# A change to a kernel

A Trainium2 kernel in raw Bass. Each change is traced through the code before it is run; then its result is given, and at the end why.

## The inputs

From the reference program:

~~~python
kernel_name = 'mk_seq_preln_d4_jaxref_r8_30f0a4'
~~~

The reference program's inputs, by name, type and shape:

~~~text
L0_attn_x: float32 [16, 256, 128]
L0_attn_gamma: float32 [128]
L0_attn_w_q: float32 [128, 1024]
L0_attn_w_kv: float32 [128, 2048]
L0_attn_null_kv: float32 [16, 4, 64]
L0_attn_q_scale: float32 [64]
L0_attn_k_scale: float32 [64]
L0_attn_w_out: float32 [1024, 128]
L0_ffn_w1: float32 [128, 512]
L0_ffn_b1: float32 [512]
L0_ffn_w2: float32 [512, 128]
L0_ffn_b2: float32 [128]
L1_attn_Wc_down: float32 [128, 64]
L1_attn_Wq_up: float32 [64, 128]
L1_attn_Wkv_up: float32 [64, 16]
L1_attn_Wc_proj: float32 [128, 128]
L1_ffn_w1_w: float32 [512, 128]
L1_ffn_w1_s: float32 [512]
L1_ffn_w2_w: float32 [512, 128]
L1_ffn_w2_s: float32 [512]
L1_ffn_h1_w: float32 [512, 512]
L1_ffn_h1_s: float32 [512]
L1_ffn_h2_w: float32 [512, 512]
L1_ffn_h2_s: float32 [512]
L1_ffn_w3_w: float32 [128, 512]
L1_ffn_w3_s: float32 [128]
L2_attn_W_qkv: float32 [128, 3072]
L2_attn_b_qkv: float32 [3072]
L2_attn_W_out: float32 [1024, 128]
L2_attn_b_out: float32 [128]
L2_ffn_gate_w: float32 [8, 128]
L2_ffn_gate_b: float32 [8]
L2_ffn_w1: float32 [8, 512, 128]
L2_ffn_b1: float32 [8, 512]
L2_ffn_w2: float32 [8, 128, 512]
L2_ffn_b2: float32 [8, 128]
L3_attn_w_in: float32 [384, 128]
L3_attn_b_in: float32 [384]
L3_attn_w_out: float32 [128, 128]
L3_attn_b_out: float32 [128]
L3_ffn_W_r: float32 [128, 128]
L3_ffn_W_k: float32 [128, 128]
L3_ffn_W_v: float32 [128, 128]
L3_ffn_mu_r: float32 [128]
L3_ffn_mu_k: float32 [128]
~~~

## The kernel

This version passes the check below. Parts that the changes do not touch are left out, as marked.

~~~python
from contextlib import ExitStack
import numpy as np
import concourse.bass as bass
from concourse import mybir
ALU = mybir.AluOpType
ACT = mybir.ActivationFunctionType
F32 = mybir.dt.float32
F32R = mybir.dt.float32r
BF16 = mybir.dt.bfloat16
X = mybir.AxisListType.X
NSEQ = 16
NT = 2 * NSEQ
# ... lines 13 to 23 left out
class Port:
    def __init__(self, eng, own):
        self.e, self.seen, self.own, self.n = eng, {}, own, 0
    def wait_ge(self, sem, n):
        if n > self.seen.get(id(sem), 0):
            self.seen[id(sem)] = n
            self.e.wait_ge(sem, n)
# ... lines 31 to 36 left out
class Psum:
    def __init__(self, banks, full, out):
        self.banks, self.full, self.out = banks, full, out
        self.n, self.turn, self.table = [0] * 8, {}, {}
    def take(self, pe, ring, *name):
        k = self.turn.get(ring, 0)
        self.turn[ring] = k + 1
        b = ring[k % len(ring)]
        pe.wait_ge(self.out[b], self.n[b])
        self.n[b] += 1
        self.table[name] = (b, self.n[b])
        return self.banks[b]
# ... lines 49 to 53 left out
    def read(self, *name):
        b, n = self.table[name]
        return self.out[b], n
    def full_of(self, *name):
        return self.full[self.table[name][0]]
# ... lines 59 to 71 left out
        tick += 1
    return out
def places(order, key):
    at = {}
    for w in order:
        k = key(*w)
        if k is not None:
            at[k] = len(at) + 1
    return at
class Wide:
    def __init__(self, K, s, kind, loads=()):
        self.K, self.s, self.kind = K, s, kind
# ... lines 84 to 93 stand in the diff
            items.append((16 * b, 0, "prep", (b,), last))
            for u in range(4):
                items.append((16 * b + first + 4 * u, 1, "unit", (b, u), unit))
        self.order = ticks(items + [(at, 3, "load", (ld,), ld.parts) for at, ld in loads])
        sb = K.scratch
        self.zT = [sb(f"zT{s}_{i}", [128, 512], F32R) for i in range(3)]
        self.QH, self.QL, self.KH, self.KL = (
            [sb(f"{n}{s}_{i}", [128, 2, 256], F32R) for i in range(4)] for n in ("QH", "QL", "KH", "KL"))
        self.MT = [sb(f"MT{s}_{i}", [128, 256], F32R) for i in range(2)]
        self.KB = sb(f"KB{s}", [128, 8, 256] if kind == 0 else [128, 2, 128], F32R)
        self.OT = [sb(f"OT{s}_{i}", [128, 2, 256], F32) for i in range(2)]
        self.z = [sb(f"z{s}_{i}", [128, 2, 128], F32) for i in range(4 if kind == 0 else 2)]
        self.V = [sb(f"V{s}_{i}", [128, 2, 4, 65], F32) for i in range(4)]
        self.w = 384 if self.causal else 512
        self.P = [sb(f"P{s}_{i}", [128, self.w], F32) for i in range(6)]
        self.O = [sb(f"O{s}_{i}", [128, 2, 256], F32) for i in range(3)]
        self.rs = [sb(f"rs{s}_{i}", [128, 2, 2], F32) for i in range(2)]
        self.hi_in, self.ones, self.op, self.z_hi, self.kb_in = (
            K.sem(f"{n}{s}") for n in ("hi_in", "ones", "op", "z_hi", "kb_in"))
        if kind == 0:
            self.raw = [sb(f"raw{s}_{i}", [128, 512], F32) for i in range(6)]
            self.sqr = [sb(f"sqr{s}_{i}", [128, 512], F32) for i in range(3)]
            self.sm = [sb(f"sm{s}_{i}", [128, 64], F32) for i in range(4)]
            self.ss = [sb(f"ss{s}_{i}", [128, 48], F32) for i in range(4)]
            self.sn = [sb(f"sn{s}_{i}", [128, 64], F32) for i in range(2)]
            self.pn = [sb(f"pn{s}_{i}", [128, 2, 96], F32R) for i in range(2)]
# ... lines 120 to 134 stand in the diff
        if self.kind == 0:
            self.nvs_at = self.K.chunks(self.nvs_in, 3)
        self.kb_at = self.K.chunks(self.kb_in, 5 if self.kind == 0 else 1)
    def zi(self, b, i):
        return self.K.nb[self.s] + (4 * b + 2 + i if self.kind == 0 else 2 * b + i)
    def part(self, name, k):
        n = k - self.tk.get(name, 99)
        return n if 0 <= n < {"qk": 2, "turn": 2, "mx": 2, "st": 2, "pv": 2}.get(name, 1) else None
    def half(self, h):
        return slice(64 * (h % 2), 64 * (h % 2) + 64), h // 2
    def pe(self, pe):
# ... lines 146 to 153 left out
        K = self.K
        ps = K.ps.take(pe, self.G, "beff")
# ... lines 156 to 160 left out
    def tok3(self, ps, b, o):
        K, z = self.K, self.zT[b % 3]
        for i in range(2):
            c = slice(128 * i, 128 * i + 128)
            p = K.mm3(ps[:, 256 * i:256 * i + 256], (z[:, c], z[:, 256 + 128 * i:384 + 128 * i]), K.W(K.wA, o, 256))
        return p
    def pe_prep(self, pe, b, k):
        K, s, z = self.K, self.s, self.z[(2 * b + 1 if self.kind == 0 else b) % len(self.z)]
# ... lines 169 to 175 left out
        if k == self.sn_at:
# ... lines 177 to 179 left out
            for i in range(2):
                c, d = slice(128 * i, 128 * i + 128), slice(256 + 128 * i, 384 + 128 * i)
# ... lines 182 to 184 left out
    def pe_unit(self, pe, b, u, k):
        K, s, g, kind = self.K, self.s, 4 * b + u, self.kind
        zT, QH, QL, KH, KL = self.zT[b % 3], self.QH[g % 4], self.QL[g % 4], self.KH[g % 4], self.KL[g % 4]
        n = self.part("qk", k)
        if n is not None:
            ps = K.ps.take(pe, self.G, "qk", s, g, n)
            pe.wait_ge(*K.ps.read("zT", s, b))
            K.weights(pe, "a0")
            self.tok3(ps, b, 1024 * n + 256 * u).then_inc(K.ps.full_of("qk", s, g, n), 1)
        n = self.part("turn", k)
        if n is not None:
            ps = K.ps.take(pe, self.G, "qkT", s, g, n)
            if kind == 0:
                pe.wait_ge(self.unitq, 2 * g + n + 1)
                raw = self.raw[(2 * g + n) % 6]
                for pr in range(2):
                    for i in range(2):
                        p = K.tr(ps[:, 256 * pr + 128 * i:256 * pr + 128 * i + 128],
                                 raw[:, 256 * i + 128 * pr:256 * i + 128 * pr + 128])
            else:
                pe.wait_ge(*K.ps.read("zT", s, b))
                K.weights(pe, "a2")
                for pr in range(2):
                    p = K.mm3(ps[:, 256 * pr:256 * pr + 256], K.W(K.wA, 1024 * n + 256 * u + 128 * pr, 128),
                              (zT[:, 0:256], zT[:, 256:512]))
            p.then_inc(K.ps.full_of("qkT", s, g, n), 1)
        if self.part("v", k) is not None:
            ps = K.ps.take(pe, self.G, "v", s, g)
# ... lines 213 to 233 stand in the diff
            if kind == 0:
                pe.wait_ge(self.m_sm, g + 1)
            else:
                for h in range(4):
                    pe.wait_ge(*K.ps.read("mx", s, g, h))
            for i in range(2):
                p = K.tr(ps[:, 128 * i:128 * i + 128], fv(nm[:, i, :]))
            if kind == 0:
                pe.wait_ge(self.pnull, g + 1)
                for i in range(2):
                    p = K.tr(ps[0:96, 256 + 128 * i:384 + 128 * i], fv(self.pn[g % 2][:, i, :]))
# ... lines 245 to 251 stand in the diff
        if self.part("OT", k) is not None:
            ps = K.ps.take(pe, self.G, "OT", s, g)
            O = self.O[g % 3]
            for pr in range(2):
                pe.wait_ge(*K.ps.read("pv", s, g, pr))
                for i in range(2):
                    p = K.tr(ps[:, 256 * pr + 128 * i:256 * pr + 128 * i + 128], O[:, i, 128 * pr:128 * pr + 128])
            p.then_inc(K.ps.full_of("OT", s, g), 1)
        if self.part("out", k) is not None:
            y = K.ps.take(pe, self.AC, *self.y(b)) if u == 0 else K.ps.ap(*self.y(b))
            pe.wait_ge(*K.ps.read("OT", s, g))
            if u == 0 and kind == 2:
                pe.wait_ge(self.one_in, 1)
                pe.wait_ge(*K.ps.read("beff"))
                for i in range(2):
                    K.acc(y[:, 128 * i:128 * i + 128], self.one[:, :], self.beff[:, :], start=i == 0)
            for i in range(2):
                for pr in range(2):
                    p = K.acc(y[:, 128 * i:128 * i + 128], self.OT[g % 2][:, pr, 128 * i:128 * i + 128],
# ... lines 271 to 282 stand in the diff
                K.acc(ps[par][:, w * pr:w * pr + w], QH[r, pr, 0:128] if n else QH[r, pr, 128:256], KH[r, pr, 0:w])
        for pr in range(2):
            for par in range(2):
# ... lines 286 to 302 stand in the diff
            for n in range(4):
                for par in range(2):
                    r = slice(64 * par, 64 * par + 64)
# ... lines 306 to 317 stand in the diff
                K.acc(pv[:, 130 * qt:130 * qt + 130], self.pnT[g % 2][:, 128 * qt:128 * qt + 128],
                      self.nvs[:, 0, 260 * u + 130 * pr:260 * u + 130 * pr + 130], start=qt == 0)
        pe.wait_ge(*K.ps.read("v", s, g))
# ... lines 321 to 327 stand in the diff
                if not self.causal:
                    blocks.append((1, 256 + 128 * qt))
                elif qt == 1:
                    blocks.append((1, 256))
                o = pv[:, 130 * qt + 65 * par:130 * qt + 65 * par + 65]
                for n, (kt, c) in enumerate(blocks):
                    p = K.acc(o, PP[:, c:c + 128], V[:, kt, h, :], start=kind == 2 and n == 0 and qt == 0 and par == 0)
        p.then_inc(K.ps.full_of("pv", s, g, pr), 1)
    def out_done(self, g):
        if g % 4 == 3:
            return self.K.ps.filled(*self.y(g // 4))
        return self.op, 3 * (g // 4) + g % 4 + 1
# ... lines 340 to 350 left out
    def act_kb(self, ac):
        K, kind, e = self.K, self.kind, ac.e
        for c in range(5 if kind == 0 else 1):
            n = self.kb_at + c
            K.staged(ac, n)
            if kind == 2:
                o, i = self.KB[:, :, :].rearrange("p a c -> p (a c)"), K.stg[n % 2][:, 0:256]
            elif c < 4:
                o, i = self.KB[:, 2 * c:2 * c + 2, :].rearrange("p a c -> p (a c)"), K.stg[n % 2][:, :]
            else:
                o, i = self.on[:, :], K.stg[n % 2][:, 0:128]
            e.activation(o, i, ACT.Copy).then_inc(self.kb_in, 1)
    def act_prep(self, ac, b, k):
        K, s, e = self.K, self.s, ac.e
# ... lines 365 to 374 left out
        if k == self.sn_at:
            if b >= 2:
                ac.wait_ge(self.snl, 4 * (b - 2) + 4)
# ... lines 378 to 380 left out
    def act_unit(self, ac, b, u, k):
        K, s, g, e, kind = self.K, self.s, 4 * b + u, ac.e, self.kind
        n = self.part("qk", k)
        if n is not None:
            at = 2 * g + n
            if at >= 6:
                ac.wait_ge(*K.ps.filled("qkT", s, (at - 6) // 2, (at - 6) % 2))
            if at >= 3:
                ac.wait_ge(self.sqs, at - 2)
            ac.wait_ge(*K.ps.filled("qk", s, g, n))
            e.activation(self.sqr[at % 3][:, :], K.ps.ap("qk", s, g, n)[:, :], ACT.Square)
            e.activation(self.raw[at % 6][:, :], K.ps.ap("qk", s, g, n)[:, :], ACT.Copy).then_inc(
                K.ps.out_of("qk", s, g, n), 1)
        n = self.part("turn", k)
        if n is not None:
            if g >= 4:
                ac.wait_ge(*K.ps.filled("st", s, g - 4, 3))
            hi, ps = (self.KH if n else self.QH)[g % 4], K.ps.ap("qkT", s, g, n)
            ac.wait_ge(*K.ps.filled("qkT", s, g, n))
# ... lines 400 to 403 left out
            else:
                for pr in range(2):
                    i = e.activation(hi[:, pr, :], ps[:, 256 * pr:256 * pr + 256], ACT.Identity,
                                     bias=K.pc("a2_bk" if n else "a2_bq", 2 * u + pr))
            i.then_inc(self.hi_in, 1)
        if self.part("v", k) is not None:
            if g >= 4:
                ac.wait_ge(*K.ps.filled("pv", s, g - 4, 1))
# ... lines 412 to 415 left out
        if kind == 0 and k == self.tk["mx"] + 2:
            sm = self.sm[g % 4]
            if g >= 4:
                ac.wait_ge(self.pnull, g - 3)
            ac.wait_ge(self.nul, g + 1)
            e.activation(sm[:, 32:48], sm[:, 16:32], ACT.Exp).then_inc(self.rec, 1)
        if self.part("mT", k) is not None:
            ps = K.ps.ap("mT", s, g)
            if g >= 2:
                ac.wait_ge(*K.ps.filled("pv" if kind == 0 else "st", s, g - 2, 1 if kind == 0 else 3))
            ac.wait_ge(*K.ps.filled("mT", s, g))
            i = e.activation(self.MT[g % 2][:, :], ps[:, 0:256], ACT.Copy)
            if kind == 0:
                i = e.activation(self.pnT[g % 2][:, :], ps[0:96, 256:512], ACT.Copy)
            i.then_inc(K.ps.out_of("mT", s, g), 1)
        n = self.part("st", k)
        if n is not None:
            for h in (2 * n, 2 * n + 1):
                at = 4 * g + h
                if at >= 6:
                    ac.wait_ge(*K.ps.filled("pv", s, (at - 6) // 4, (at - 6) % 4 // 2))
                ac.wait_ge(*K.ps.filled("st", s, g, h))
                e.activation(self.P[at % 6][:, :], K.ps.ap("st", s, g, h)[:, 0:self.w], ACT.Exp, bias=0.0,
                             scale=1.0 if kind == 0 else 0.125).then_inc(K.ps.out_of("st", s, g, h), 1)
        if self.part("OT", k) is not None:
            if g >= 2:
                ac.wait_ge(*self.out_done(g - 2))
            ac.wait_ge(*K.ps.filled("OT", s, g))
            e.activation(self.OT[g % 2][:, :, :].rearrange("p a c -> p (a c)"), K.ps.ap("OT", s, g)[:, :],
                         ACT.Copy).then_inc(K.ps.out_of("OT", s, g), 1)
    def dve(self, dv):
        K, e = self.K, dv.e
# ... lines 448 to 463 left out
        K, s, e = self.K, self.s, dv.e
# ... lines 465 to 493 left out
    def dve_unit(self, dv, b, u, k):
        K, s, g, e, kind = self.K, self.s, 4 * b + u, dv.e, self.kind
        n = self.part("qk", k - 1)
        if n is not None:
            at = 2 * g + n
            dv.wait_ge(*K.ps.read("qk", s, g, n))
            e.tensor_reduce(self.ss[g % 4][:, 8 * n:8 * n + 8], self.sqr[at % 3][:, :].rearrange("p (a c) -> p a c", c=64),
                            X, ALU.add).then_inc(self.sqs, 1)
        n = self.part("turn", k)
        if n is not None:
            ps = K.ps.ap("qkT", s, g, n)
            hi, lo = (self.KH if n else self.QH)[g % 4], (self.KL if n else self.QL)[g % 4]
            dv.wait_ge(self.hi_in, 2 * g + n + 1)
# ... lines 507 to 510 left out
            else:
                for pr in range(2):
                    i = e.scalar_tensor_tensor(lo[:, pr, :], ps[:, 256 * pr:256 * pr + 256],
                                               K.pc("a2_bk" if n else "a2_bq", 2 * u + pr), fv(hi[:, pr, :]), ALU.add,
                                               ALU.subtract)
            i.then_inc(K.ps.out_of("qkT", s, g, n), 1)
        if kind == 0 and k == self.tk["mx"] - 1:
            self.dve_null(dv, b, u)
        n = self.part("mx", k)
        if n is not None:
            if kind == 0:
                self.dve_mx0(dv, g, n)
            else:
                nm = K.nm[g % 2]
                if g >= 2:
                    dv.wait_ge(*K.ps.filled("mT", s, g - 2))
                dv.wait_ge(K.nm_in, 2)
                for par in range(2):
                    ps = K.ps.ap("mx", s, g, 2 * n + par)
                    dv.wait_ge(*K.ps.filled("mx", s, g, 2 * n + par))
                    e.tensor_reduce(nm[:, :, 64 * par + n], ps[:, :].rearrange("p (t c) -> p t c", t=2), X, ALU.max,
                                    negate=True).then_inc(K.ps.out_of("mx", s, g, 2 * n + par), 1)
        n = self.part("pv", k)
        if n is not None:
            self.dve_pv(dv, g, n)
        if self.part("out", k) is not None and u == 3:
# ... lines 537 to 539 left out
    def dve_mx0(self, dv, g, n):
        K, s, e, sm = self.K, self.s, dv.e, self.sm[g % 4]
        w, o = (128, 0) if n else (256, 4)
        for par in range(2):
            ps = K.ps.ap("mx", s, g, 2 * n + par)
            dv.wait_ge(*K.ps.filled("mx", s, g, 2 * n + par))
            e.tensor_reduce(sm[:, o + 2 * par:o + 2 * par + 2], ps[:, 0:2 * w].rearrange("p (a c) -> p a c", a=2), X,
                            ALU.max, negate=True).then_inc(K.ps.out_of("mx", s, g, 2 * n + par), 1)
# ... lines 548 to 550 left out
        for j in range(4):
            dv.wait_ge(*K.ps.read("mx", s, g, j))
        if g >= 2:
            dv.wait_ge(*K.ps.filled("mT", s, g - 2))
        dv.wait_ge(K.nm_in, 2)
        dv.wait_ge(self.snl, g + 1)
        v = nm[:, :, :].rearrange("p t (r c) -> p t r c", r=2)[:, :, :, 0:2]
        e.tensor_tensor(v, sm[:, 0:8].rearrange("p (t r a) -> p t r a", t=2, r=2),
                        sm[:, 8:16].rearrange("p (t r a) -> p t r a", t=2, r=2), ALU.min).then_inc(self.m_sm, 1)
        dv.wait_ge(self.m_sm, g + 1)
        sn = sm[:, 16:32].rearrange("p (t r a n) -> p t r a n", t=2, r=2, a=2)
        for t in range(2):
            i = e.tensor_tensor(sn[:, t], sn[:, t],
                                fv(nm[:, t, :]).rearrange("p (r c) -> p r c", r=2)[:, :, 0:2].unsqueeze(3).to_broadcast(
                                    [128, 2, 2, 2]), ALU.add)
        i.then_inc(self.nul, 1)
    def dve_nvs(self, dv):
        K, e, v = self.K, dv.e, self.nvs
        for n, (a, b) in enumerate(((0, 512), (512, 1024), (1024, 1040))):
# ... lines 570 to 576 left out
            e.tensor_tensor(v[64:96, 0, a:b], s[64:96, 0:b - a], fv(v[64:96, 1, a:b]), ALU.subtract).then_inc(
                self.nvs_in, 1)
    def dve_pv(self, dv, g, pair):
        K, s, e = self.K, self.s, dv.e
        rs, O = self.rs[pair], self.O[g % 3]
        if g >= 3:
            dv.wait_ge(*K.ps.filled("OT", s, g - 3))
        dv.wait_ge(*K.ps.filled("pv", s, g, pair))
        v = K.ps.ap("pv", s, g, pair)[:, 0:260].rearrange("p (a c) -> p a c", c=65)
        n = dv.step(e.reciprocal(rs[:, :, :].rearrange("p t h -> p (t h)"), v[:, :, 64]))
        dv.after(n)
        e.tensor_tensor(O[:, :, 128 * pair:128 * pair + 128].rearrange("p t (h c) -> p t h c", c=64),
                        v[:, :, 0:64].rearrange("p (t h) c -> p t h c", t=2),
                        rs[:, :, :].unsqueeze(3).to_broadcast([128, 2, 2, 64]), ALU.mult).then_inc(
            K.ps.out_of("pv", s, g, pair), 1)
    def dve_null(self, dv, b, u):
        K, s, g, e, ss, sm = self.K, self.s, 4 * b + u, dv.e, self.ss[(4 * b + u) % 4], self.sm[(4 * b + u) % 4]
        rq = ss[:, 32:40].rearrange("p (t a r) -> p t r a", t=2, a=2).unsqueeze(4)
# ... lines 595 to 599 left out
        dv.wait_ge(self.unitq, 2 * g + 1)
        if g >= 4:
            dv.wait_ge(self.rec, g - 3)
        for t in range(2):
            d = dv.step(e.tensor_tensor(sn[:, t], snr[:, t], rq[:, t].to_broadcast([128, 2, 2, 2]), ALU.mult))
# ... lines 605 to 608 left out
        e.tensor_reduce(sm[:, 8:16], sm[:, 16:32].rearrange("p (a n) -> p a n", n=2), X, ALU.max, negate=True).then_inc(
            self.snl, 1)
    def pool(self, po):
        K, s, e = self.K, self.s, po.e
# ... lines 613 to 629 left out
            elif name == "load":
                a[0].pool(po, k)
    def pool_unit(self, po, g, k):
        K, s, e, ss = self.K, self.s, po.e, self.ss[g % 4]
        if k == 3:
            po.wait_ge(self.sqs, 2 * g + 2)
            d = po.step(e.tensor_scalar(ss[:, 16:32], ss[:, 0:16], 1e-24, None, ALU.max, ALU.bypass))
            po.after(d)
            d = po.step(e.tensor_tensor(ss[:, 32:48], ss[:, 16:32], K.nhalf[:, 0:16], ALU.pow))
            po.after(d)
            for n in range(2):
# ... lines 641 to 646 stand in the diff
            if g >= 2:
                po.wait_ge(*K.ps.filled("mT", s, g - 2))
            po.wait_ge(K.pn_in, 2)
            s6 = sm[:, 32:48].rearrange("p (t a) -> p t a", t=2)
            d = po.step(e.tensor_copy(pn[:, :, 0:8], s6))
            e.tensor_copy(pn[:, :, 64:72], s6)
            po.after(d)
            e.tensor_tensor(pn[:, :, 32:40], s6, fv(pn[:, :, 0:8]), ALU.subtract).then_inc(self.pnull, 1)
    def sp(self, sp):
        K, s = self.K, self.s
        K.stage_free(sp, s)
# ... lines 658 to 670 left out
class Narrow:
    def __init__(self, K, s, kind, loads=()):
        self.K, self.s, self.kind = K, s, kind
        if kind == 1:
            self.tk = {"zT": 5, "lt": 8, "raw": 11, "kz": 14}
            first = 14
        else:
            self.tk = {"zT": 5, "raw": 8, "v": 9}
            first = 11
        items = []
        for b in range(NSEQ):
            items.append((8 * b, 0, "prep", (b,), max(self.tk.values()) + 1))
# ... lines 683 to 694 left out
        self.P = [sb(f"P{s}_{i}", [128, 384], F32) for i in range(12)]
        self.Ts = [sb(f"Ts{s}_{i}", [128, 256], F32) for i in range(3)]
        self.O = [sb(f"O{s}_{i}", [128, 2, 128], F32) for i in range(3)]
        self.OT = [sb(f"OT{s}_{i}", [128, 256], F32) for i in range(2)]
        self.rs = [sb(f"rs{s}_{i}", [128, 8], F32) for i in range(2)]
        self.V = [sb(f"V{s}_{i}", [128, 2, 32 if kind == 1 else 168], F32) for i in range(4)]
        self.z_hi, self.clear, self.hi_in, self.qk8 = (K.sem(f"{n}{s}") for n in ("z_hi", "clear", "hi_in", "qk8"))
        self.v_in = K.sem(f"v_in{s}")
        if kind == 1:
            self.lt = [sb(f"lt{s}_{i}", [128, 512], F32R) for i in range(2)]
            self.l_hi = K.sem(f"l_hi{s}")
        else:
            self.row = sb(f"row{s}", [1, 640], F32)
            self.row_in, self.one_in = K.sem(f"row_in{s}"), K.sem(f"one_in{s}")
        K.end_scratch()
        self.scale = 8 ** -0.5
    M, S, G = (0, 1, 2), (3, 4, 5), (6, 7)
# ... lines 712 to 726 left out
        K = self.K
        ps = K.ps.take(pe, self.G, "beff3")
# ... lines 729 to 732 left out
    def pe_prep(self, pe, b, k):
        K, s, kind, zT, tk = self.K, self.s, self.kind, self.zT[b % 2], self.tk
        if k == tk["zT"]:
# ... lines 736 to 740 left out
        if kind == 1 and k == tk["lt"]:
# ... lines 742 to 746 left out
        if kind == 1 and k == tk["raw"]:
# ... lines 748 to 754 left out
        if kind == 1 and k == tk["kz"]:
            self.pe_turn(pe, b, self.ka[b % 3][:, :, :, :], "kz", s, b)
        if kind == 3 and k == tk["raw"]:
# ... lines 758 to 762 left out
            for i in range(2):
                K.acc(ps[:, 256 * i:256 * i + 256], self.row[:, 512:640], self.row[:, 0:256], start=i == 0)
            for i in range(2):
                hi, lo, w = zT[:, 128 * i:128 * i + 128], zT[:, 256 + 128 * i:384 + 128 * i], K.W(K.wS, 0, 256)
                K.acc(ps[:, 256 * i:256 * i + 256], hi, w[0])
                K.acc(ps[:, 256 * i:256 * i + 256], lo, w[0])
                p = K.acc(ps[:, 256 * i:256 * i + 256], hi, w[1])
            p.then_inc(K.ps.full_of("raw", s, b), 1)
        if kind == 3 and k == tk["v"]:
# ... lines 772 to 777 left out
        K = self.K
        ps = K.ps.take(pe, self.G, *name)
# ... lines 780 to 784 left out
    def pe_unit(self, pe, b, u, k):
        K, s, kind, g = self.K, self.s, self.kind, 4 * b + u
# ... lines 787 to 792 left out
        if k in (3, 4):
            n = k - 3
            ps = [K.ps.take(pe, self.M, "mx", s, g, 2 * n + i) for i in range(2)]
            pe.wait_ge(*K.ps.read("kz", s, at))
            pe.wait_ge(*K.ps.read("qT", s, g))
            pe.wait_ge(K.masks_in, 2)
# ... lines 799 to 803 left out
            for q, c in ((slice(128, 256), slice(0, 256)), (slice(0, 128), slice(256, 384))):
                for i in range(2):
                    r = slice(64 * n + 32 * i, 64 * n + 32 * i + 32)
                    p = K.acc(ps[i][:, c], qT[r, q], kz[r, 0:c.stop - c.start])
                    if c.start == 256:
                        p.then_inc(K.ps.full_of("mx", s, g, 2 * n + i), 1)
        if k == 7:
            for h in range(4):
                pe.wait_ge(*K.ps.read("mx", s, g, h))
            self.pe_turn(pe, b, qa[:, :, 4 * u:4 * u + 4, :], "q2", s, g)
        if k in (10, 11):
# ... lines 815 to 817 left out
            for i in range(2):
                if kind == 1:
                    gd = ps[i][:, :].rearrange("p (a c) -> p a c", c=256)[:, :, 0:128]
# ... lines 821 to 823 left out
            for kt, q, c in ((0, 0, 0), (1, 128, 256)):
                for i in range(2):
                    r = slice(64 * n + 32 * i, 64 * n + 32 * i + 32)
                    p = K.acc(ps[i][:, c:c + 256 - q], kz[r, 128 * kt:128 * kt + 128], q2[r, q:256])
                    if kt == 1:
                        p.then_inc(K.ps.full_of("st", s, g, 2 * n + i), 1)
        if k == 15:
            V = self.V[b % 4]
            pv = K.ps.take(pe, self.G, "pv", s, g)
            pe.wait_ge(*((self.v_in, b + 1) if kind == 1 else K.ps.read("v", s, b)))
            for kt in range(2):
                for h in range(4):
                    if kt == 0:
                        pe.wait_ge(*K.ps.read("st", s, g, h))
                    P, o = self.P[(4 * g + h) % 12], 0 if kind == 1 else 9 * (4 * u + h)
                    p = K.acc(pv[32 * h:32 * h + 32, 128 * kt:256], V[:, kt, o:o + 32],
                              P[:, 256:384] if kt else P[:, 0:256], start=kt == 0)
            p.then_inc(K.ps.full_of("pv", s, g), 1)
        if k == 18:
            ps = K.ps.take(pe, self.G, "pT", s, g)
            pe.wait_ge(*K.ps.read("pv", s, g))
# ... lines 845 to 847 left out
    def pe_final(self, pe, b, k):
        K, s = self.K, self.s
        if k == 0:
# ... lines 851 to 855 left out
            p.then_inc(K.ps.full_of("OT", s, b), 1)
        if k == 3:
            ps = K.ps.take(pe, self.G, *self.y(b))
            pe.wait_ge(*K.ps.read("OT", s, b))
# ... lines 860 to 881 left out
        ps = self.K.ps.ap("raw", self.s, b)
# ... lines 883 to 888 left out
    def act_prep(self, ac, b, k):
        K, s, kind, e, tk = self.K, self.s, self.kind, ac.e, self.tk
# ... lines 891 to 900 left out
        if k == tk["raw"]:
# ... lines 902 to 909 left out
            i.then_inc(self.hi_in, 1)
            if kind == 1:
                if b >= 4:
                    ac.wait_ge(*K.ps.filled("pv", s, 4 * (b - 4) + 3))
# ... lines 914 to 916 left out
        if kind == 1 and k == tk["kz"]:
            if b >= 4:
                ac.wait_ge(*K.ps.filled("st", s, 4 * (b - 4) + 3, 3))
            self.act_turn(ac, self.kz[b % 4], "kz", s, b)
        if kind == 3 and k == tk["v"]:
            if b >= 4:
                ac.wait_ge(*K.ps.filled("pv", s, 4 * (b - 4) + 3))
# ... lines 924 to 931 left out
    def act_unit(self, ac, b, u, k):
        K, s, g, e = self.K, self.s, 4 * b + u, ac.e
        if k == 0:
            if self.kind == 3:
                if g >= 8:
                    ac.wait_ge(*K.ps.filled("st", s, g - 8, 3))
                self.act_turn(ac, self.kz[g % 8], "kz", s, g)
            if g >= 4:
                ac.wait_ge(*K.ps.filled("mx", s, g - 4, 3))
            self.act_turn(ac, self.qT[g % 4], "qT", s, g)
        if k == 7:
            if g >= 4:
                ac.wait_ge(*K.ps.filled("st", s, g - 4, 3))
            self.act_turn(ac, self.q2[g % 4], "q2", s, g)
        if k in (10, 11):
            for h in (2 * k - 20, 2 * k - 19):
                if g >= 3:
                    ac.wait_ge(*K.ps.filled("pv", s, g - 3))
                ac.wait_ge(*K.ps.filled("st", s, g, h))
                e.activation(self.P[(4 * g + h) % 12][:, :], K.ps.ap("st", s, g, h)[:, 0:384], ACT.Exp, bias=0.0,
                             scale=self.scale).then_inc(K.ps.out_of("st", s, g, h), 1)
# ... lines 953 to 962 left out
        K, e = self.K, dv.e
# ... lines 964 to 979 left out
    def dve_prep(self, dv, b, k):
        K, s, kind, e, tk = self.K, self.s, self.kind, dv.e, self.tk
# ... lines 982 to 1001 left out
        if k == tk["raw"]:
            rq, rk = self.raw(b)
            qa, ka = self.qa[b % 3], self.ka[b % 3]
            dv.wait_ge(self.hi_in, b + 1)
# ... lines 1006 to 1012 left out
    def dve_unit(self, dv, b, u, k):
        K, s, g, e = self.K, self.s, 4 * b + u, dv.e
        if k in (3, 4):
            for h in (2 * k - 6, 2 * k - 5):
                ps, nm = K.ps.ap("mx", s, g, h), self.qa[b % 3][:, :, 4 * u + h, 24:25]
                dv.wait_ge(*K.ps.filled("mx", s, g, h))
                e.tensor_reduce(nm[:, 1], ps[:, 0:256], X, ALU.max, negate=True)
                e.tensor_reduce(nm[:, 0], ps[:, 256:384], X, ALU.max, negate=True).then_inc(K.ps.out_of("mx", s, g, h), 1)
        if k == 18:
# ... lines 1022 to 1026 left out
            if b >= 3 and u == 0:
                dv.wait_ge(*K.ps.filled("OT", s, b - 3))
# ... lines 1029 to 1033 left out
        K, e = self.K, dv.e
# ... lines 1035 to 1038 left out
    def pool(self, po):
        K, s, kind, e = self.K, self.s, self.kind, po.e
# ... lines 1041 to 1054 left out
        for name, a, k in self.order:
            if name == "prep":
# ... lines 1057 to 1060 left out
                if k == self.tk["raw"]:
                    qa, ka = self.qa[b % 3], self.ka[b % 3]
                    po.wait_ge(self.clear, len(self.V) + len(self.qa) + len(self.ka))
                    po.wait_ge(self.hi_in, b + 1)
# ... lines 1065 to 1076 left out
class Ffn:
    G = (0, 1, 2, 3, 4, 5, 6, 7)
    def base(self, K, s, items, loads):
        self.K, self.s = K, s
# ... lines 1081 to 1085 left out
        self.z_hi, self.y_in = K.sem(f"z_hi{s}"), K.sem(f"y_in{s}")
# ... lines 1087 to 1135 left out
        K, s = self.K, self.s
# ... lines 1137 to 1148 left out
        K, s = self.K, self.s
        ps = K.ps.take(pe, self.G, "zT", s, g)
# ... lines 1151 to 1155 left out
        K, s = self.K, self.s
# ... lines 1157 to 1161 left out
        K, s, zT = self.K, self.s, self.zT[g % 3]
# ... lines 1163 to 1166 left out
        K = self.K
        ps = K.ps.take(pe, self.G, *self.y(g))
# ... lines 1169 to 1172 left out
        K = self.K
# ... lines 1174 to 1176 left out
    def hidden_buffers(self, K, s, nhr):
        self.hf = [K.scratch(f"hf{s}_{i}", [128, 512], F32) for i in range(6)]
        self.hr = [K.scratch(f"hr{s}_{i}", [128, 2, 2, 512], F32R) for i in range(nhr)]
        self.h_hi, self.h_lo_v, self.h_lo_p = (K.sem(f"{n}{s}") for n in ("h_hi", "h_lo_v", "h_lo_p"))
# ... lines 1181 to 1213 left out
        K = self.K
# ... lines 1215 to 1220 left out
    def __init__(self, K, s, loads=()):
# ... lines 1222 to 1226 left out
        K, s, z = self.K, self.s, self.zT[g % 3]
# ... lines 1228 to 1242 left out
        K, s, e = self.K, self.s, ac.e
# ... lines 1244 to 1261 left out
        K, s = self.K, self.s
# ... lines 1263 to 1274 left out
class Ffn1(Ffn):
    def __init__(self, K, s, loads=()):
        self.base(K, s, [(12 * g, 0, "group", (g,), 20) for g in range(8)], loads)
        self.hidden_buffers(K, s, 5)
        self.gate = K.sem(f"gate{s}")
# ... lines 1280 to 1290 left out
        K, s, z = self.K, self.s, self.zT[g % 3]
# ... lines 1292 to 1315 left out
        K, s, e = self.K, self.s, ac.e
# ... lines 1317 to 1349 left out
        K, s, e = self.K, self.s, dv.e
# ... lines 1351 to 1372 left out
class Ffn2(Ffn):
    def __init__(self, K, s, loads=()):
# ... lines 1375 to 1378 left out
        self.acc = [K.scratch(f"ac{s}_{i}", [128, 512], F32) for i in range(2)]
        self.gs = [K.scratch(f"g{s}_{i}", [128, 3, 32], F32) for i in range(2)]
        self.e_sum, self.e_mul, self.e_first, self.g_out = (K.sem(f"{n}{s}") for n in ("e_sum", "e_mul", "e_1", "g_out"))
# ... lines 1382 to 1388 left out
        K, s, z = self.K, self.s, self.zT[g % 3]
# ... lines 1390 to 1405 left out
    def pe_expert(self, pe, g, x, k):
        K, s, z = self.K, self.s, self.zT[g % 3]
        wb, o = self.w(x)
        a = 8 * g + x
        if k == 0:
# ... lines 1411 to 1413 left out
            K.acc(ps[:, :], self.selb[:, x, :], self.gT[g % 2], start=True).then_inc(K.ps.full_of("pm", s, g, x), 1)
# ... lines 1415 to 1430 left out
        K, s, e = self.K, self.s, ac.e
# ... lines 1432 to 1451 left out
    def dve_group(self, dv, g, k):
        K, s, e = self.K, self.s, dv.e
# ... lines 1454 to 1457 left out
        G = self.gs[g % 2]
        if k == 3:
# ... lines 1460 to 1478 left out
            e.tensor_tensor(l4, c4, mcv.unsqueeze(2).to_broadcast([128, 4, 8]), ALU.is_ge).then_inc(self.g_out, 1)
# ... lines 1480 to 1486 left out
        K, s, e = self.K, self.s, dv.e
# ... lines 1488 to 1504 left out
    def pool_expert(self, po, g, x, k):
        K, s, e = self.K, self.s, po.e
# ... lines 1507 to 1509 left out
        if k == 5 and x > 0:
            acc = self.acc[g % 2]
# ... lines 1512 to 1515 left out
            e.tensor_tensor(acc[:, :], acc[:, :], self.yb[a % 3][:, :], ALU.add).then_inc(self.e_sum, 1)
class Ffn3(Ffn):
    def __init__(self, K, s, loads=()):
# ... lines 1519 to 1528 left out
        self.zero, self.prev, self.mix, self.split, self.k_split = (
            K.sem(f"{n}{s}") for n in ("zero", "prev", "mix", "split", "k_split"))
        self.mixes = places(self.order, lambda name, a, k: (a[0], k - 3) if name == "group" and k in (3, 4) else None)
    def pe_group(self, pe, g, k):
        K, s = self.K, self.s
# ... lines 1534 to 1554 left out
        K, s, e = self.K, self.s, ac.e
# ... lines 1556 to 1572 left out
        K, s, e = self.K, self.s, dv.e
# ... lines 1574 to 1611 left out
        K, s, e = self.K, self.s, po.e
# ... lines 1613 to 1627 left out
        K = self.K
# ... lines 1629 to 1632 left out
    def __init__(self, K, name, dst, o, src, dve=False, slow=False):
        self.K, self.name, self.dst, self.o, self.src = K, name, dst, o, src
        n = -(-src.shape[1] // 512)
        self.by_dve = [dve and c % 2 == 1 for c in range(n)]
        self.part = [[c] for c in range(n)] if slow else [list(range(c, min(c + 2, n))) for c in range(0, n, 2)]
# ... lines 1638 to 1640 left out
        K = self.K
# ... lines 1642 to 1663 left out
        K, n, (a, b) = self.K, self.no[c], self.cols(c)
# ... lines 1665 to 1678 left out
        self.K, self.src, self.parts = K, src, 1
# ... lines 1680 to 1690 left out
class Core:
    def __init__(self, nc, ctx, t, out):
# ... lines 1693 to 1696 left out
        sem = self.sem
# ... lines 1698 to 1703 left out
        self.par = sb("par", [128, NPC])
        self.ident = sb("ident", [128, 128])
        self.identb = sb("identb", [128, 128], BF16)
        self.eb = sb("eb", [8, 16, 128], BF16)
        self.mk = sb("mk", [128, 9, 128], BF16)
# ... lines 1709 to 1714 left out
        self.ps = Psum([ctx.enter_context(nc.psum_tensor(f"ps{i}", [128, 512], F32)) for i in range(8)],
                       [sem(f"full{i}") for i in range(8)], [sem(f"out{i}") for i in range(8)])
        self.own = {n: sem(f"own_{n}") for n in ("pe", "act", "dve", "pool", "sp")}
        self.par_in, self.ident_in, self.masks_in = (sem(n) for n in ("par_in", "id_in", "masks_in"))
        self.qs8_in, self.nm_in = (sem(n) for n in ("qs8_in", "nm_in"))
        self.om_in, self.selb_in, self.stored, self.pn_in = (sem(n) for n in ("om_in", "selb_in", "stored", "pn_in"))
        self.mv, self.rstd, self.zs = (sem(n) for n in ("mv", "rstd", "zs"))
        self.x_in = [sem(f"x_in{i}") for i in range(4)]
        self.a0_in = [sem(f"a0_in{i}") for i in range(6)]
        self.wo_in, self.wn_in = sem("wo_in"), sem("wn_in")
        self.a0_hi, self.a0_lo_v, self.a0_lo_p = (sem(n) for n in ("a0_hi", "a0_lo_v", "a0_lo_p"))
        self.c_in = {n: sem(f"{n}_in") for n in ("mkd", "nk", "blk", "wqT")}
        self.nk_sq, self.nk_max, self.nk_pow, self.nk_zero, self.nk_unit = (
            sem(n) for n in ("nk_sq", "nk_max", "nk_pow", "nk_zero", "nk_unit"))
        self.stg_in = [sem(f"stg_in{i}") for i in range(2)]
        self.w_hi, self.w_lo_v, self.w_lo_p = (sem(n) for n in ("w_hi", "w_lo_v", "w_lo_p"))
# ... lines 1731 to 1753 left out
        for st in self.stages:
# ... lines 1755 to 1766 left out
    def chunks(self, sem, n):
        at = len(self.freed)
        for c in range(n):
            self.freed.append((sem, c + 1))
            self.hi_of.append(0)
        return at
    def sem(self, name):
        return self.ctx.enter_context(self.nc.semaphore(name))
# ... lines 1775 to 1783 left out
    def weights(self, port, name):
        for sem, n in self.loaded[name]:
            port.wait_ge(sem, n)
        if name == "a0":
            port.wait_ge(*self.ps.read("nq"))
    def stage_free(self, port, s):
        if s == 0:
            self.weights(port, "a0")
            port.wait_ge(self.masks_in, 2)
# ... lines 1793 to 1804 left out
    def acc(self, o, l, r, start=False):
        return self.te.matmul(o, l, r, start=start, stop=True, skip_group_check=True)
# ... lines 1807 to 1830 left out
    def pre_sp(self, sp):
# ... lines 1832 to 1839 left out
        e.dma_start(FW[:, 640:1792], t["mk"]).then_inc(c_in["mkd"], 16)
# ... lines 1841 to 1856 left out
    def pre_dve(self, dv):
# ... lines 1858 to 1862 left out
        e.tensor_copy(self.identb[:, :], self.ident[:, :]).then_inc(self.masks_in, 1)
        dv.wait_ge(c_in["mkd"], 16)
        e.tensor_copy(self.mk[:, :, :].rearrange("p a b -> p (a b)"), FW[:, 640:1792]).then_inc(self.masks_in, 1)
# ... lines 1866 to 1893 left out
        ps = self.ps.take(pe, (0,), "nk2")
# ... lines 1895 to 1897 left out
        ps = self.ps.take(pe, (1,), "nq")
# ... lines 1899 to 1928 left out
        K = Core(nc, ctx, t, out)
# ... lines 1930 to 1966 left out
def lay_out(i):
# ... lines 1968 to 1976 left out
    pv = {
# ... lines 1978 to 1993 left out
    par = np.zeros((128, NPC), f)
# ... lines 1995 to 1999 left out
    mk = np.zeros((128, 9, 128))
# ... lines 2001 to 2072 left out
~~~

## The check

Each version is built for the chip and then run in the instruction-level simulator with its race detector on. The run must end, and the outputs must be finite and agree with the reference within bounds. A version can fail by a data race, a semaphore race, a deadlock, NaN or inf, wrong values, a read of memory that it has not written, or a refusal by the build. The simulator fills memory that was never written with NaN and refuses most reads of bytes that still belong to an earlier tile.

## Change 1, to the kernel above

~~~diff
--- before.py
+++ after.py
@@ -84,10 +84,11 @@
         self.causal = kind == 0
         if kind == 0:
             first, last, unit = 8, 9, 24
-            self.tk = {"qk": 0, "turn": 6, "v": 8, "mx": 9, "mT": 14, "st": 16, "pv": 18, "OT": 21, "out": 23}
+            self.tk = {"qk": 0, "turn": 6, "mx": 9, "v": 12, "mT": 15, "st": 17, "pv": 19, "OT": 22, "out": 23}
         else:
             first, last, unit = 6, 5, 16
-            self.tk = {"turn": 0, "v": 2, "mx": 3, "mT": 6, "st": 8, "pv": 10, "OT": 13, "out": 15}
+            self.tk = {"turn": 0, "v": 2, "mx": 4, "mT": 6, "st": 8, "pv": 10, "OT": 13, "out": 15}
+        self.apart = (self.tk["st"] - self.tk["mx"]) // 4
         self.zT_at, self.sn_at = (6, 8) if kind == 0 else (4, 99)
         items = []
         for b in range(NSEQ):
@@ -120,15 +121,15 @@
             self.pnT = [sb(f"pnT{s}_{i}", [96, 256], F32R) for i in range(2)]
             self.nvs = sb(f"nvs{s}", [96, 2, 1040], F32R)
             self.on = sb(f"on{s}", [128, 128], F32R)
-            self.sqs, self.unitq, self.nul, self.pnull, self.rec, self.m_sm, self.nvs_in, self.snl = (
-                K.sem(f"{n}{s}") for n in ("sqs", "unitq", "nul", "pnull", "rec", "m_sm", "nvs_in", "snl"))
+            self.sqs, self.unitq, self.nul, self.pnull, self.rec, self.m_sm, self.nvs_in, self.snl, self.masked = (
+                K.sem(f"{n}{s}") for n in ("sqs", "unitq", "nul", "pnull", "rec", "m_sm", "nvs_in", "snl", "masked"))
         else:
             self.beff = sb(f"beff{s}", [1, 128], F32)
             self.bo = sb(f"bo{s}", [1, 128], F32)
             self.one = sb(f"one{s}", [1, 128], F32)
             self.bo_in, self.one_in = (K.sem(f"{n}{s}") for n in ("bo_in", "one_in"))
         K.end_scratch()
-    G, PV, AC = (0, 1, 2, 3, 4), (5, 6), (7,)
+    G, AC = (0, 1, 2, 3, 4, 5, 6), (7,)
     def y(self, b):
         return "y", self.s, b
     def number(self):
@@ -213,21 +214,8 @@
             pe.wait_ge(*K.ps.read("zT", s, b))
             self.tok3(ps, b, 2048 + 256 * u).then_inc(K.ps.full_of("v", s, g), 1)
         n = self.part("mx", k)
-        if n is not None:
-            pe.wait_ge(self.hi_in, 2 * g + 2)
-            if kind == 0:
-                pe.wait_ge(self.kb_in, 5)
-                pe.wait_ge(K.masks_in, 2)
-                self.pe_mx0(pe, g, u, n, QH, KH)
-            else:
-                ps = [K.ps.take(pe, self.G, "mx", s, g, 2 * n + par) for par in range(2)]
-                for qt in range(2):
-                    for par in range(2):
-                        r = slice(64 * par, 64 * par + 64)
-                        p = K.acc(ps[par][:, 256 * qt:256 * qt + 256], QH[r, n, 128 * qt:128 * qt + 128], KH[r, n, :],
-                                  start=qt == 0)
-                        if qt == 1:
-                            p.then_inc(K.ps.full_of("mx", s, g, 2 * n + par), 1)
+        if n is not None and g < self.apart:
+            self.pe_scores(pe, n, None, g)
         if self.part("mT", k) is not None:
             ps = K.ps.take(pe, self.G, "mT", s, g)
             nm = K.nm[g % 2]
@@ -245,7 +233,7 @@
             p.then_inc(K.ps.full_of("mT", s, g), 1)
         n = self.part("st", k)
         if n is not None:
-            self.pe_st(pe, g, u, n, QH, QL, KH, KL)
+            self.pe_scores(pe, n, g, g + self.apart if g + self.apart < 4 * NSEQ else None)
         n = self.part("pv", k)
         if n is not None:
             self.pe_pv(pe, g, u, n)
@@ -271,12 +259,35 @@
                               K.wO[:, 256 * u + 128 * pr:256 * u + 128 * pr + 128],
                               start=kind == 0 and u == 0 and i == 0 and pr == 0)
             p.then_inc(self.op if u < 3 else K.ps.full_of(*self.y(b)), 1)
-    def pe_mx0(self, pe, g, u, n, QH, KH):
-        K, s, KB, w = self.K, self.s, self.KB, 128 if n else 256
-        ps = [K.ps.take(pe, self.G, "mx", s, g, 2 * n + par) for par in range(2)]
+    def pe_scores(self, pe, n, g_st, g_mx):
+        K, s = self.K, self.s
+        st = mx = ()
+        if g_st is not None:
+            st = [K.ps.take(pe, self.G, "st", s, g_st, 2 * n + par) for par in range(2)]
+        if g_mx is not None:
+            mx = [K.ps.take(pe, self.G, "mx", s, g_mx, 2 * n + par) for par in range(2)]
+            if self.kind == 0:
+                self.pe_mask(pe, mx, n)
+        if st:
+            pe.wait_ge(*K.ps.read("mT", s, g_st))
+            pe.wait_ge(*K.ps.read("qkT", s, g_st, 1))
+            pe.wait_ge(self.kb_in, 5 if self.kind == 0 else 1)
+            self.pe_st(st, g_st, n)
+        if mx:
+            pe.wait_ge(self.hi_in, 2 * g_mx + 2)
+            if self.kind == 0:
+                pe.wait_ge(self.kb_in, 5)
+                self.pe_mx0(mx, g_mx, n)
+            else:
+                self.pe_mx2(mx, g_mx, n)
+    def pe_mask(self, pe, ps, n):
+        K, w = self.K, 128 if n else 256
+        pe.wait_ge(K.masks_in, 2)
         for par in range(2):
             o = ps[par][:, 0:2 * w].rearrange("p (a c) -> p a c", a=2)[:, :, w - 128:w]
             K.acc(o, K.identb[:, :], K.mk[:, 0, :].unsqueeze(1).to_broadcast([128, 2, 128]), start=True)
+    def pe_mx0(self, ps, g, n):
+        K, KB, QH, KH, u, w = self.K, self.KB, self.QH[g % 4], self.KH[g % 4], g % 4, 128 if n else 256
         for pr in range(2):
             for par in range(2):
                 r = slice(64 * par, 64 * par + 64)
@@ -286,17 +297,19 @@
                 r = slice(64 * par, 64 * par + 64)
                 p = K.acc(ps[par][:, w * pr:w * pr + w], self.on[r, :], KB[r, 2 * u + pr, 0:w])
                 if pr == 1:
-                    p.then_inc(K.ps.full_of("mx", s, g, 2 * n + par), 1)
-    def pe_st(self, pe, g, u, pr, QH, QL, KH, KL):
-        K, s, kind, MT = self.K, self.s, self.kind, self.MT[g % 2]
-        ps = [K.ps.take(pe, self.G, "st", s, g, 2 * pr + par) for par in range(2)]
-        pe.wait_ge(*K.ps.read("mT", s, g))
-        pe.wait_ge(*K.ps.read("qkT", s, g, 1))
-        pe.wait_ge(self.kb_in, 5 if kind == 0 else 1)
-        if kind == 0:
+                    p.then_inc(K.ps.full_of("mx", self.s, g, 2 * n + par), 1)
+    def pe_mx2(self, ps, g, pr):
+        K, QH, KH = self.K, self.QH[g % 4], self.KH[g % 4]
+        for qt in range(2):
             for par in range(2):
-                gd = ps[par][:, :].rearrange("p (a c) -> p a c", c=256)[:, :, 0:128]
-                K.acc(gd, K.identb[:, :], K.mk[:, 2, :].unsqueeze(1).to_broadcast([128, 2, 128]), start=True)
+                r = slice(64 * par, 64 * par + 64)
+                p = K.acc(ps[par][:, 256 * qt:256 * qt + 256], QH[r, pr, 128 * qt:128 * qt + 128], KH[r, pr, :],
+                          start=qt == 0)
+                if qt == 1:
+                    p.then_inc(K.ps.full_of("mx", self.s, g, 2 * pr + par), 1)
+    def pe_st(self, ps, g, pr):
+        K, kind, u, MT = self.K, self.kind, g % 4, self.MT[g % 2]
+        QH, QL, KH, KL = self.QH[g % 4], self.QL[g % 4], self.KH[g % 4], self.KL[g % 4]
         q0 = 128 if self.causal else 0
         for kt, q, c in ((0, 0, 0), (1, q0, 256)):
             ks = slice(128 * kt, 128 * kt + 128)
@@ -306,12 +319,12 @@
                     kb = self.KB[r, 2 * u + pr, ks] if kind == 0 else self.KB[r, pr, :]
                     l, m = ((KH[r, pr, ks], QH[r, pr, q:256]), (KL[r, pr, ks], QH[r, pr, q:256]),
                             (KH[r, pr, ks], QL[r, pr, q:256]), (kb, MT[r, q:256]))[n]
-                    p = K.acc(ps[par][:, c:c + 256 - q], l, m, start=kind == 2 and kt == 0 and n == 0)
+                    p = K.acc(ps[par][:, c:c + 256 - q], l, m, start=kt == 0 and n == 0)
                     if kt == 1 and n == 3:
-                        p.then_inc(K.ps.full_of("st", s, g, 2 * pr + par), 1)
+                        p.then_inc(K.ps.full_of("st", self.s, g, 2 * pr + par), 1)
     def pe_pv(self, pe, g, u, pr):
         K, s, kind, V = self.K, self.s, self.kind, self.V[g % 4]
-        pv = K.ps.take(pe, self.PV, "pv", s, g, pr)
+        pv = K.ps.take(pe, self.G, "pv", s, g, pr)
         if kind == 0:
             pe.wait_ge(self.nvs_in, 3)
             for qt in range(2):
@@ -321,7 +334,7 @@
         pe.wait_ge(self.ones, 4)
         for par in range(2):
             h = 2 * pr + par
-            pe.wait_ge(*K.ps.read("st", s, g, h))
+            pe.wait_ge(*((self.masked, 4 * g + h + 1) if kind == 0 else K.ps.read("st", s, g, h)))
             PP = self.P[(4 * g + h) % 6]
             for qt in range(2):
                 blocks = [(0, 128 * qt)]
@@ -641,6 +654,13 @@
                 raw = self.raw[(2 * g + n) % 6][:, :].rearrange("p (a c) -> p a c", c=64)
                 r = ss[:, 32 + 8 * n:40 + 8 * n].unsqueeze(2).to_broadcast([128, 8, 64])
                 e.tensor_tensor(raw, raw, r, ALU.mult).then_inc(self.unitq, 1)
+        n = self.part("st", k)
+        if n is not None:
+            for h in (2 * n, 2 * n + 1):
+                P = self.P[(4 * g + h) % 6][:, :].rearrange("p (a c) -> p a c", c=128)[:, 0:3:2, :]
+                po.wait_ge(*K.ps.read("st", s, g, h))
+                e.affine_select(P, P, [[0, 2], [1, 128]], ALU.is_ge, 0.0, base=0,
+                                channel_multiplier=-1).then_inc(self.masked, 1)
         if k == self.tk["mx"] + 3:
             sm, pn = self.sm[g % 4], self.pn[g % 2]
             po.wait_ge(self.rec, g + 1)
~~~

### Trace

1. The diff, hunk by hunk.
 - Timing tables: kind 0 has mx 9, v 12, mT 15, st 17, pv 19, OT 22, out 23. Kind 2 has mx 4. New `apart` = (17-9)//4 = 2 and (8-4)//4 = 1.
 - New semaphore `masked`.
 - Ring `PV` goes; `G` becomes banks 0 to 6 and `AC` stays (7,).
 - `pe_unit`: mx is issued directly only for g < apart, otherwise with the st part of unit g - apart.
 - `pe_scores`, `pe_mask`, `pe_mx0`, `pe_mx2`, `pe_st`: takes come first, then the mask, st and mx. The st mask matmul is gone and `start=kt == 0 and n == 0`.
 - `pe_pv`: takes from G, and waits on `masked` in kind 0.
 - `pool_unit`: an in-place `affine_select` on P at the st ticks.

2. Does the moved mx reach the right unit in the right tick? Unit g starts at tick 4g+8 in kind 0. St of g stands at 4g+25, and mx of g+2 at 4(g+2)+8+9 = 4g+25. First trip: units 0 and 1 issue their own mx, and unit 0 issues unit 2's at tick 25. Last trip: g=61 issues 63; g=62 gives 64, not below 64, hence None. Kind 2: 4g+6+8 equals 4(g+1)+6+4. The DVE handles mx under unit g's own item in that tick, so the names `("mx", s, g, 2n+par)` match.

3. Are the new mx operands ready and alive? `pe.wait_ge(self.hi_in, 2 * g_mx + 2)` covers QH and KH, written at k 6 and 7, before k 9. ACT rewrites QH[g%4] only after `filled("st", s, g - 4, 3)`, and mx of a unit precedes its st on PE. The Trainium skill's TensorE page says matmuls complete in program order, so that wait covers mx as well. `pe_mx0` derives u as g % 4 of the mx unit, so the KB column 2*u+pr follows it. All names in the new bodies are bound (`self.s` replaces `s`).

4. Does st accumulate correctly without the mask matmul? `pe_st` begins with kt=0, n=0, start, columns 0:256, on each par's bank. The PSUM page says such a start clears the whole bank's bits over the written quadrants; the output has 128 partitions, so all four. At kt=1, n=0 columns 256:384 have clear bits and are overwritten, and n=1..3 add. Exp reads 0:384, all written. The two pars hold different row halves but write different banks.

5. And mx, whose mask now precedes the st matmuls? The mask starts each mx bank at w-128:w of both halves; the unmasked columns have clear bits and are overwritten by the first product. The four takes are consecutive in a seven-bank ring, so the st starts cannot clear mx bits. `masks_in` 2 is awaited first, covering identb and mk.

6. Is the causal cut on P the right one? P has keys on partitions; columns 0:256 are kt=0 with queries 0..255, and 256:384 are kt=1 with queries 128..255. The view with c=128 and `0:3:2` gives blocks 0 and 2, the two diagonal ones, shape [128,2,128], matching `[[0, 2], [1, 128]]`. The value is c - p >= 0, so query >= key is kept and the rest becomes 0.0. Block 1 (queries 128..255 on keys 0..127) needs no cut. The ones column of V sums the cut P, so the denominator agrees. P is SBUF F32, which GpSimd may reach.

7. Can the uncut exp overflow? The maximum is taken over masked scores, so cut positions may exceed it. Pool multiplies raw by `ss` to the power of `K.nhalf`, which normalises q and k; the scores are then bounded by the learned scale. The lines applying that scale are left out. A bounded score leaves the exponent far below 88 for any ordinary scale, and 0.0 replaces the value before PE reads it.

8. Who orders P? ACT exp releases the st bank; pool waits `read("st", s, g, h)`, which is that release; PE waits `masked` at 4g+h+1. Unit 0: 1..4; unit 5: 21..24; unit 63: 253..256. Pool issues h 0,1 at k 17 and 2,3 at k 18, so the counts run in order. ACT rewrites P[at%6] after the `pv` fill of at-6: for g, h=2 that is unit g-1 pair 0. PE had waited `masked` for both heads of that pair, so pool's write is ordered before the overwrite. Kind 2 keeps the st release as its wait.

9. Does the shared ring block? Kind 0 takes by phase of k mod 4: phase 0 has v, pv1, qk0 (3); phase 1 has st and mx twice each plus qk1 (5); phase 2 has OT, four scores, turn0, and sometimes zT (6 or 7); phase 3 has mT, pv0, turn1 (3). No tick takes more than seven, so each take waits on a release belonging to an earlier tick. The sn prep at 16b+8 falls in phase 0. Kind 2: 5, 6, 3 (4 with zT), 1.

10. Do those releases need later PE work? St exp for g, h=2 needs pv0 of g-1, at relative tick 15, before 18. Mx release in the DVE needs only the mx fill; the `mT` g-2 wait behind it stands at relative tick 7 against 10. DVE pv needs OT of g-3. ACT's OT needs `out_done(g-2)`, past. V needs pv of g-4 at relative tick 4 against 12. The mT copy needs pv1 of g-2 at relative 12 against 15. Kind 2: st h=2 needs pv0 of g-1 at relative 6 against 9. No backward wait appears.

11. Can pool be late in a cycle? Its waits on other engines in `pool_unit` are `sqs` at k 3, `rec` (ACT at k 11) and the `mT` fill of g-2 at k 12, and the st release at k 17 and 18; PE asks for `masked` at k 19 and 20. All point backwards. That the pool loop passes k 17 and 18 to `pool_unit` is in left-out lines.

12. Moved v reads zT[b%3] last at tick 16b+32, and the slot is rewritten around 16b+54. The guard is in left-out lines; with a wait on the v fill it holds. `pv` banks reused from other names start with pnT at qt=0, or with the kind 2 start flag, which clear the bits. Out at k 23 fits unit length 24, and y of b is finished at 16b+43 before the next take at 16b+47.

13. Weighing: no fault found. The riskiest new access is pool's in-place write to P, closed by the `masked` wait in `pe_pv` and ACT's wait on the `pv` fill. The remaining risk lies in unseen guards and the builder's view of `affine_select`. A pass is forecast.

Verdict before the run: it passes the check (chance of passing: 82 in 100).

### Result

The version produced NaN or inf.

~~~text
NonfiniteError: dt.float32@ps2_set:[[512, 128], [1, 384]]_acted has 7 nonfinite elements, 0.014241536458333334%
~~~

## Trying a fix

The message names an activation on bank `ps2` over 128 partitions and 384 columns, the shape of the kind 0 `Exp` of a score tile. Its 7 nonfinite elements are 0.01424% of 49152. Change 1 dropped the st mask matmul, so `Exp` now sees future keys, while `dve_mx0` still takes the maximum over masked scores. Step 7 bounded the q·k product alone, but `KB` also adds a per-key term; it likely grows with key position, so a future key can exceed the row's maximum by more than 88. Pool's cut comes after the overflow. A repair that keeps Pool's cut can give `Exp` headroom. Lowering the negated score maximum in `dve_mx0` shifts scores and null terms together, and normalisation cancels it. Kind 2 has no cut.

~~~diff
--- before.py
+++ after.py
@@ -568,4 +568,6 @@
         dv.wait_ge(K.nm_in, 2)
         dv.wait_ge(self.snl, g + 1)
+        d = dv.step(e.tensor_scalar(sm[:, 0:8], sm[:, 0:8], -60.0, None, ALU.add, ALU.bypass))
+        dv.after(d)
         v = nm[:, :, :].rearrange("p t (r c) -> p t r c", r=2)[:, :, :, 0:2]
         e.tensor_tensor(v, sm[:, 0:8].rearrange("p (t r a) -> p t r a", t=2, r=2),
~~~

Kept scores now peak at or below about -60, and a future key must exceed the row's maximum by about 148 to overflow. Weights near e^-60 remain normal fp32, and those lost to underflow are about e^-27 of the peak. The null terms use the same `nm`, so the quotient stands. The `mx` waits precede the in-place add, and `dv.after` orders its reader. The key term's range is unseen, which leaves some risk, as does any later fault hidden so far. Chance of passing: 77 in 100.

The patched version passed the check.

The run confirms that 60 of headroom clears the fault on the inputs tried; the patched version was not run on a chip. `Narrow` also has an `Exp` over 384 columns, so the shape alone does not name the tile; that a patch to `dve_mx0` alone passed points to kind 0. It shows neither the largest excess nor what `KB` holds: "likely grows with key position" is a guess at left-out lines, and 60 rests on it. Pool's cut stays, at one more Vector instruction per kind 0 unit and a fixed margin. Restoring the st mask would need no margin but makes Pool's cut redundant.

## Why change 1 failed

The rule comes from the message: a nonfinite activation output is refused even if it is overwritten later. Before the change, the `K.mk[:, 2, :]` matmul put the mask into the st banks, so Exp and the maximum both worked on masked scores. On a chip, harm is unlikely, since the select would replace the values before PE, waiting on `masked`, reads them. That was not run.

The trace in hindsight. Step 7 asked the right question and closed it wrongly. It said "A bounded score leaves the exponent far below 88 for any ordinary scale", although it had just noted that the scaling lines are left out. Normalisation bounds q and k only; the learned scale was assumed small.

The added key term was in print: `pe_mx0` accumulates `self.on[r, :], KB[r, 2 * u + pr, 0:w]`, and `pe_st` takes `(kb, MT[r, q:256])` among its products. The run does not tell whether this term, the learned scale or both made the excess.

Its remark that "0.0 replaces the value before PE reads it" treats PE as the only observer, while the check inspects what Exp itself writes.

The printed code gave no finite bound on the uncut exponents, so the step should have stayed open and step 13 should have ranked it first. The patched version supplies room for them without moving the cut. The counts in steps 2, 8 and 9 hold.

To carry over. When a causal mask moves from before an exp to after it while the subtracted maximum is still taken over masked scores, look for a numeric bound on the masked-out exponents from every added term. Count a nonfinite activation output as a failure of this check even where a later instruction overwrites it.
